# A change to a kernel

A Trainium2 kernel in raw Bass. Each change is traced through the code before it is run; then its result is given, and at the end why.

## The inputs

From the reference program:

~~~python
kernel_name = 'mk_flamingo_gated_d4_seqx_r8_b01a31'
~~~

The reference program's inputs, by name, type and shape:

~~~text
x: float32 [2, 512, 128]
ctx_768: float32 [2, 154, 96]
mask_1x1xSxS2_bk0: bool [1, 1, 512, 154]
g_xattn: float32 [4]
g_ffn: float32 [4]
L0_xattn_Wq: float32 [128, 1024]
L0_xattn_Wk: float32 [96, 1024]
L0_xattn_Wv: float32 [96, 1024]
L0_xattn_Wo: float32 [1024, 128]
L0_xattn_bo: float32 [128]
L0_ffn_weight: float32 [128, 128]
L0_ffn_bias: float32 [128]
L1_xattn_ln_gamma: float32 [128]
L1_xattn_ln_beta: float32 [128]
L1_xattn_Wq: float32 [128, 1024]
L1_xattn_Wkv: float32 [96, 2048]
L1_xattn_Wo: float32 [1024, 128]
L1_xattn_bo: float32 [128]
L1_ffn_sim_matrix: float32 [128, 16]
L1_ffn_gates: float32 [16]
L1_ffn_q_proj: float32 [16, 128, 64]
L1_ffn_k_proj: float32 [16, 128, 64]
L1_ffn_v_proj: float32 [16, 128, 64]
L1_ffn_o_proj: float32 [16, 64, 128]
L2_xattn_Wq: float32 [128, 128]
L2_xattn_Wk: float32 [128, 96]
L2_xattn_Wv: float32 [128, 96]
L2_xattn_Wo: float32 [128, 128]
L2_xattn_bo: float32 [128]
L2_ffn_shared_up: float32 [2, 64, 128]
L2_ffn_shared_down: float32 [2, 128, 64]
L2_ffn_routed_up: float32 [16, 64, 128]
L2_ffn_routed_down: float32 [16, 128, 64]
L2_ffn_router_w: float32 [16, 128]
L3_xattn_w_q: float32 [128, 128]
L3_xattn_b_q: float32 [128]
L3_xattn_w_k: float32 [96, 128]
L3_xattn_b_k: float32 [128]
L3_xattn_w_v: float32 [96, 128]
L3_xattn_b_v: float32 [128]
L3_xattn_w_o: float32 [128, 128]
L3_xattn_b_o: float32 [128]
L3_ffn_W_r: float32 [128, 128]
L3_ffn_W_k: float32 [128, 128]
L3_ffn_W_v: float32 [128, 128]
L3_ffn_mu_r: float32 [128]
L3_ffn_mu_k: float32 [128]
~~~

## The kernel

This version passes the check below. Parts that the changes do not touch are left out, as marked.

~~~python
import numpy as np
import concourse.bass as bass
from concourse import mybir
from concourse.alu_op_type import AluOpType as ALU
F32 = mybir.dt.float32
BF16 = mybir.dt.bfloat16
F16 = mybir.dt.float16
FP8 = mybir.dt.float8e4
U8 = mybir.dt.uint8
ACT = mybir.ActivationFunctionType
AX = mybir.AxisListType
P = 128
B, SEQ, C = 2, 512, 128
TILES = B * SEQ // P
TPB = SEQ // P
KEYS, KPAD = 154, 160
KREM = KPAD - P
CTX = 96
NE = 16
# ... lines 20 to 24 left out
UNITS = [h // 4 for h in HEADS]
UNIT0 = [TILES * sum(UNITS[:l]) for l in range(4)]
# ... lines 27 to 31 left out
    at = 0
# ... lines 33 to 53 left out
def build(nc, x, w128, w96, rows, mask, cf32, cbf, out):
    def sb(name, shape, dt=F32):
        return nc.alloc_sbuf_tensor(name, shape, dt)
# ... lines 57 to 60 left out
    X = sb("X", [P, TILES, C])
# ... lines 62 to 70 left out
    half = sb("half", [P, 1])
    G = [sb(f"G{s}", [P, B, 16, KEYS]) for s in range(2)]
    VOM = [sb(f"VOM{s}", [P, B, 16, C]) for s in range(2)]
    VOR = [sb(f"VOR{s}", [P, B, 4, C]) for s in range(2)]
    WOM = sb("WOM", [P, 5, 4 * C])
    KT = sb("KT", [P, 2, B, KPAD])
    VT = sb("VT", [P, 2, B, KPAD])
# ... lines 78 to 100 left out
    w8T = sb("w8T", [P, C], BF16)
    u16 = sb("u16", [P, 2, C], F16)
    ub = sb("ub", [P, 2, C])
# ... lines 104 to 110 stand in the diff
    T3 = sb("T3", [96, 2, SEQ], BF16)
    t3a = sb("t3a", [NE, SEQ])
    t3b = sb("t3b", [NE, SEQ], BF16)
    q1 = sb("q1", [64, SEQ])
    k1 = sb("k1", [64, SEQ])
    v1 = sb("v1", [P, TPB, 64])
# ... lines 117 to 122 left out
    bank = [psum[:, i, :] for i in range(8)]
    def w(name, n=None, off=0):
        at, size = W128[name]
        at += GROUP_SHIFT[max(i for i in range(4) if at >= GROUP_AT[i])]
        return w128_sb[:, at + off:at + off + (size if n is None else n)]
    def wc(name, n=None, off=0):
        at, size = W96[name]
        return w96_sb[0:CTX, at + off:at + off + (size if n is None else n)]
    at = W96["wk0"][0]
    ys, PC, PCT, ge = (w96_sb[:, at + i * 2 * SEQ:at + (i + 1) * 2 * SEQ].rearrange("p (s n) -> p s n", s=2) for i in range(4))
    def row(name):
        at, size = ROWS[name]
        return rows_sb[:, at:at + size]
    ident = cf_sb[:, 0:P]
# ... lines 137 to 147 left out
    names = ("warm_ready", "setup_pool", "mask_ready", "tgh_ready", "tg_ready", "botg_ready", "w8_step", "w8_ready",
             "kv_psum", "kt_sb", "vt_sb", "g_psum", "g_sb", "vo_psum", "vom_sb", "vor_sb", "wom_sb",
             "stats", "mvs", "ves", "rstds", "lnout", "fstats", "fmvs", "fves", "frstds", "flnout", "f0_upd", "f3_upd", "rwt_sb", "xt_psum", "xt_sb", "q_psum", "q_sb",
# ... lines 151 to 157 stand in the diff
    def ln_index(l, t, second=False):
        return [0, 8, 24, 32][l] + (2 * t + second if l == 1 else t)
    def dve_ln_stats(dve, n, src):
# ... lines 161 to 163 left out
    def pool_ln(pool, n):
        pool.wait_ge(S["mvs"], n + 1)
        pool.tensor_scalar(ve[:, n % 2, :], mv[:, n % 2, 1:2], LN_EPS, 1.0, ALU.add, ALU.mult).then_inc(S["ves"], 1)
        pool.wait_ge(S["ves"], n + 1)
        pool.tensor_tensor(rstd[:, n % 2, :], ve[:, n % 2, :], half[:, :], ALU.pow).then_inc(S["rstds"], 1)
    def dve_ln_apply(dve, n, src, dst):
        dve.wait_ge(S["rstds"], n + 1)
        dve.tensor_scalar(dst, src, mv[:, n % 2, 0:1], rstd[:, n % 2, :], ALU.subtract, ALU.mult).then_inc(S["lnout"], 1)
    def dve_f_stats(dve, l, t):
# ... lines 173 to 177 left out
        dve.bn_stats(st6f[:, n % 2, :], X[:, t, :]).then_inc(S["fstats"], 1)
        dve.wait_ge(S["fstats"], n + 1)
        dve.bn_aggr(mvf[:, n % 2, :], st6f[:, n % 2, :]).then_inc(S["fmvs"], 1)
    def pool_f_ln(pool, l, t):
        n = TILES * l + t
        pool.wait_ge(S["fmvs"], n + 1)
        pool.tensor_scalar(vef[:, n % 2, :], mvf[:, n % 2, 1:2], LN_EPS, 1.0, ALU.add, ALU.mult).then_inc(S["fves"], 1)
        pool.wait_ge(S["fves"], n + 1)
        pool.tensor_tensor(rstdf[:, n % 2, :], vef[:, n % 2, :], half[:, :], ALU.pow).then_inc(S["frstds"], 1)
    def dve_f_apply(dve, l, t):
# ... lines 188 to 194 left out
        dve.tensor_scalar(xf[:, n % 2, :], X[:, t, :], mvf[:, n % 2, 0:1], rstdf[:, n % 2, :], ALU.subtract, ALU.mult).then_inc(S["flnout"], 1)
    bank6_read = [(S["vom_sb"], 16)]
    def bank6(pe, sem_name, count):
        pe.wait_ge(*bank6_read[0])
        bank6_read[0] = (S[sem_name], count)
    KV0 = [0, 8, 16, 17, 18]
    WARM, WARM2 = 12, 2
    warm = sb("warm", [P, 512], BF16)
    HEAD2 = 8
    def pe_pre16(pe):
        def kv(n):
            l, blk = divmod(n, HEAD2)
# ... lines 207 to 214 left out
        for i in range(WARM):
            pe.matmul(bank[7][:, :], warm[:, 0:P], warm[:, :], start=True, stop=True)
        kv(0)
        for i in range(WARM2):
            pe.matmul(bank[7][:, :], warm[:, 0:P], warm[:, :], start=True, stop=True)
        for n in range(2 * HEAD2):
            l, blk = divmod(n, HEAD2)
            if l == 0 and blk % 4 == 0:
                pe.wait_ge(in_w0[blk // 4], 32)
            elif blk == 0:
# ... lines 225 to 228 left out
            for j in range(2):
                r = slice(64 * j, 64 * j + 64)
                mm = pe.matmul(bank[2 + j][:, 0:B * KEYS], w(f"wqT{l}", 128, 128 * blk)[r, :], KT[r, n % 2, :, 0:KEYS],
                               start=True, stop=True)
            mm.then_inc(S["g_psum"], 1)
# ... lines 234 to 245 left out
            for b in range(B):
                for j in range(2):
                    r = slice(64 * j, 64 * j + 64)
                    q = 32 * (2 * (blk % 2) + j)
                    mm = pe.matmul(bank[5 + 2 * j][q:q + 32, b * C:(b + 1) * C], VT[r, n % 2, b, P:KPAD],
                                   w(f"wo{l}", 128, 128 * blk)[r, :], start=True, stop=True)
            mm.then_inc(S["vo_psum"], 1)
# ... lines 253 to 278 left out
    def dve_setup(dve):
        dve.wait_ge(in_mask, 16)
        dve.tensor_scalar(maskb[:, :, :], mask_u8[:, :, :], -LOWEST, LOWEST, ALU.mult, ALU.add).then_inc(S["mask_ready"], 1)
# ... lines 282 to 286 left out
        dve.tensor_scalar(wt[2][:, 0:NE], sg[:, :], 1.0, None, ALU.add).then_inc(S["sg_1"], 1)
# ... lines 288 to 305 left out
        dve.tensor_tensor(w8T[:, :], wt[0][:, :], wt[1][:, :], ALU.add).then_inc(S["w8_ready"], 1)
# ... lines 307 to 335 left out
    def pe_pre1_unit(pe, l, k):
# ... lines 337 to 345 left out
        for j in range(4):
            mm = pe.matmul(bank[3][32 * j:32 * j + 32, 0:C], VT[:, n % 2, b, P:KPAD], WOM[:, WOM0[l] + g, j * C:(j + 1) * C], start=True, stop=True)
        mm.then_inc(S["vo_psum"], 1)
# ... lines 349 to 359 left out
    def pool_pre1_wo(pool):
        pool.wait_ge(in_w[3], 16)
        for l in (2, 3):
            hm = hm2 if l == 2 else hm3
            for g in range(UNITS[l]):
                last = pool.tensor_tensor(WOM[:, WOM0[l] + g, :].rearrange("p (h c) -> p h c", h=4),
# ... lines 366 to 368 left out
    def dve_pre1_kv(dve, l):
# ... lines 370 to 372 left out
        if l == 3:
            dve.tensor_scalar(VT[:, n % 2, :, :], vsrc, w("bv3"), None, ALU.add).then_inc(S["vt_sb"], 1)
        else:
            dve.tensor_copy(VT[:, n % 2, :, :], vsrc).then_inc(S["vt_sb"], 1)
    def pool_pre1_g(pool, l):
# ... lines 378 to 380 left out
        for b in range(B):
            last = pool.tensor_tensor(G[l % 2][:, b, 0:HEADS[l], :],
# ... lines 383 to 393 left out
    def pre1(eng, kind, b, i):
        part, l, k = PRE1[(b, i)]
        if kind == "pe" and i == START:
            eng.wait_ge(S["ys_ready"], (NE + 8) * b + NE)
# ... lines 398 to 411 left out
    def pe_scores(pe, l, t, g):
        u = UNIT0[l] + UNITS[l] * t + g
        a = TILES * l + t
        pe.wait_ge(S["exps"], u + 1)
        if g == 0:
            pe.wait_ge(S["q_sb"] if l >= 2 else S["xt_sb"], (a + 1) if l < 2 else (a - 2 * TILES + 1))
# ... lines 418 to 422 left out
        for i in range(2):
            dst = sview(u)[i][:, 0:2 * KEYS]
            h = 4 * g + 2 * i
            mm = pe.matmul(dst, lhs, G[l % 2][:, t // TPB, h:h + 2, :], start=True, stop=(l != 1))
            if l == 1:
                mm = pe.matmul(dst, identb, maskb[:, t % TPB, :].unsqueeze(1).to_broadcast([P, 2, KEYS]),
                               start=False, stop=True)
        mm.then_inc(S["scores"], 1)
    def dve_max(dve, l, t, g):
        u = UNIT0[l] + UNITS[l] * t + g
        dve.wait_ge(S["scores"], u + 1)
        dve.wait_ge(S["exps"], u + 1)
        last = dve.tensor_reduce((nmr if l == 1 else nm)[:, u % 2, :].rearrange("p (i h) -> p i h", i=2),
                                 psum[:, 2 * (u % 2):2 * (u % 2) + 2, 0:2 * KEYS].rearrange("p i (h k) -> p i h k", h=2), AX.X, ALU.max, negate=True)
        if l == 1:
            last.then_inc(S["rawmax"], 1)
            dve.wait_ge(S["rawmax"], u - UNIT0[1] + 1)
            last = dve.tensor_scalar(nm[:, u % 2, :], nmr[:, u % 2, :], MASKED_ROW, None, ALU.min)
        last.then_inc(S["negmax"], 1)
    def act_exp(act, l, t, g, half):
        u = UNIT0[l] + UNITS[l] * t + g
        if half == 0:
# ... lines 445 to 447 left out
        for j in (2 * half, 2 * half + 1):
            a = act.activation(E[:, u % 2, j, 0:KEYS], sview(u)[j // 2][:, (j % 2) * KEYS:(j % 2 + 1) * KEYS], ACT.Exp,
                               bias=nm[:, u % 2, j:j + 1], accum_out=rs[:, u % 2, j:j + 1])
        if half == 1:
            a.then_inc(S["exps"], 1)
    def dve_norm(dve, l, t, g):
        u = UNIT0[l] + UNITS[l] * t + g
        dve.wait_ge(S["exps"], u + 3)
# ... lines 456 to 458 left out
        r = rr[:, u % 2, :].unsqueeze(2)
        dve.tensor_tensor(NM[:, u % 2, :, :], E[:, u % 2, :, 0:P], r.to_broadcast([P, 4, P]), ALU.mult)
        dve.tensor_tensor(NR[:, u % 2, :, 0:KEYS - P], E[:, u % 2, :, P:KEYS], r.to_broadcast([P, 4, KEYS - P]), ALU.mult).then_inc(S["probs"], 1)
    def pe_turn(pe, l, t, g):
        u = UNIT0[l] + UNITS[l] * t + g
# ... lines 464 to 470 stand in the diff
    def act_pt(act, l, t, g):
        u = UNIT0[l] + UNITS[l] * t + g
        act.wait_ge(S["pt_psum"], u + 3)
        act.wait_ge(S["pv"], u + 1)
        act.activation(PT[:, u % 2, :, :], psum[:, 4:6, :].rearrange("p b q -> p (b q)")[:, 0:5 * P].rearrange("p (j q) -> p j q", j=5), ACT.Copy).then_inc(S["pt_sb"], 1)
    def pe_pv(pe, l, t, g):
        u = UNIT0[l] + UNITS[l] * t + g
# ... lines 478 to 485 left out
        pe.wait_ge(S["pt_sb"], u + 3)
# ... lines 487 to 492 left out
    def pool_xbias(pool, l, t):
# ... lines 494 to 497 left out
        pool.tensor_tensor(X[:, t, :], X[:, t, :], bo_tg[:, l, :], ALU.add).then_inc(S["xbias"], 1)
    def dve_xupd(dve, l, t):
        a = TILES * l + t
        dve.wait_ge(S["pv"], 2 + UNIT0[l] + UNITS[l] * (t + 1))
        dve.wait_ge(S["xbias"], a + 1)
        dve.scalar_tensor_tensor(X[:, t, :], bank[7][:, 0:C], tg[:, l:l + 1], X[:, t, :],
                                 ALU.mult, ALU.add).then_inc(S["xupd"], 1)
# ... lines 505 to 533 left out
    def pe_xT(pe, l, t):
# ... lines 535 to 538 left out
        pe.transpose(bank[6][:, 0:P], xn[:, t % 2, :], ident).then_inc(S["xt_psum"], 1)
    def act_xT(act, l, t):
        a = TILES * l + t
        act.wait_ge(S["xt_psum"], a + 3)
        if l < 2:
            if a >= 2:
                act.wait_ge(S["scores"], UNIT0[l] + UNITS[l] * t - UNITS[l] if t >= 1 else UNIT0[l] - UNITS[l - 1])
        elif a - 2 * TILES >= 2:
            act.wait_ge(S["q_psum"], a - 2 * TILES - 1)
        src = bank[6][:, 0:P]
        if l == 1:
            act.activation(xT[:, t % 2, :], src, ACT.Identity, bias=w("beta"), scale=w("gamma")).then_inc(S["xt_sb"], 1)
# ... lines 551 to 564 stand in the diff
    def act_q(act, l, t):
        if l < 2:
            return
        q = TILES * (l - 2) + t
        act.wait_ge(S["q_psum"], q + 1)
        if q >= 2:
            act.wait_ge(S["scores"], UNIT0[l] + UNITS[l] * (t - 1) if t >= 1 else UNIT0[l] - UNITS[l - 1])
        src = qbank(l, t)
        if l == 3:
            act.activation(qT[:, t % 2, :], src, ACT.Identity, bias=bq_s[:, :], scale=SCALE[l]).then_inc(S["q_sb"], 1)
        else:
            act.activation(qT[:, t % 2, :], src, ACT.Copy, scale=SCALE[l]).then_inc(S["q_sb"], 1)
    bq_s = sb("bq_s", [P, 1])
# ... lines 578 to 591 stand in the diff
                if kind == "act":
                    ((nothing, nothing, nothing, act_xT) if l == 1 else (nothing, nothing, act_xT, act_q))[p](eng, l, tile)
    def attention(layers, eng, kind, first, last):
        us = [(l, t, g) for l in layers for t in range(TILES) for g in range(UNITS[l])]
        n = len(us)
        per = UNITS[layers[0]]
        for i in range(first, n + last):
            if kind != "dve":
                prepare(eng, kind, layers, i)
                for at, l in enumerate(layers):
                    ahead(eng, kind, l, i - at * TILES * per)
                    gate(eng, kind, l, 0, i - at * TILES * per)
# ... lines 604 to 611 stand in the diff
                    pe_f3_v(eng, tile_at(3, i, 7))
                if 3 <= i < n + 3:
                    pe_pv(eng, *us[i - 3])
            if kind == "act":
                if 0 <= i < n:
# ... lines 617 to 624 stand in the diff
                if 4 <= i < n + 4 and us[i - 4][2] == per - 1:
                    dve_xupd(eng, *us[i - 4][0:2])
                prepare(eng, kind, layers, i)
                for at, l in enumerate(layers):
                    ahead(eng, kind, l, i - at * TILES * per)
                if 0 <= i < n:
                    dve_max(eng, *us[i])
                if 1 <= i < n + 1:
                    dve_norm(eng, *us[i - 1])
                for at, l in enumerate(layers):
                    gate(eng, kind, l, 0, i - at * TILES * per)
# ... lines 636 to 645 stand in the diff
        at = GATE[(l, b)]
        m = 2 * (l - 1) + b
        if i == at["norm"] and kind == "pool" and l == 1:
            pool_f1_norm(eng, b)
        if i == at["logits"] and kind == "pe":
            pe_logits(eng, l, b)
        if kind == "dve":
            for part, when in enumerate(at["a"]):
                if i == when and l == 1:
                    dve_gate1a(eng, b, part)
                elif i == when:
                    dve_gate2a(eng, b)
            for part, when in enumerate(at["b"]):
                if i == when and l == 1:
                    dve_gate1b(eng, b)
                elif i == when:
                    dve_gate2b(eng, b, part)
        if i == at["exp"] and kind == "act":
            (act_gate1 if l == 1 else act_gate2)(eng, b)
        if i == at["turn"]:
            if kind == "pe":
                pe_rwT(eng, m)
            if kind == "act":
                act_rwT(eng, m)
            if kind == "pool" and m != 2:
                pool_t3(eng, m)
        if i == at["place"] and kind == "dve":
            (dve_t3 if m == 2 else dve_t3_place)(eng, m)
# ... lines 674 to 676 left out
    def ahead(eng, kind, l, i):
        per = UNITS[l]
        def tile(at):
            return tile_at(l, i, at)
        if kind == "dve" and tile(0) is not None:
            dve_f_stats(eng, l, tile(0))
        if kind == "pool" and tile(0) is not None:
            pool_f_ln(eng, l, tile(0))
        if kind == "dve" and tile(1) is not None:
            dve_f_apply(eng, l, tile(1))
            if l == 0:
                dve_f0_fp8(eng, tile(1))
        turn = tile([5, 3, 2, 2][l])
        if kind == "pe" and turn is not None:
            (pe_f0_turn if l == 0 else pe_y)(eng, l, turn)
        if kind == "act" and turn is not None:
            (act_f0 if l == 0 else act_y)(eng, l, turn)
        if l == 0 and tile(6) is not None:
            if kind == "pe":
                pe_f0(eng, tile(6))
            if kind == "dve":
                dve_f0_out(eng, tile(6))
        if l == 1:
            sim_norm(eng, kind, i)
        if l == 3 and kind == "dve":
            if tile(8) is not None:
                dve_f3_out(eng, tile(8))
            if tile(6) is not None:
                dve_f3_square(eng, tile(6))
            if tile(3) is not None:
                dve_f3_mix(eng, tile(3))
        if l == 3 and kind == "pe" and tile(5) is not None:
            pe_f3_rk(eng, tile(5))
        if l == 3 and kind == "act" and tile(5) is not None:
            act_f3(eng, tile(5))
    def sim_norm(eng, kind, i):
        if kind == "dve" and i == 3:
            eng.wait_ge(in_w[2], 16)
            eng.tensor_tensor(wt[1][:, 0:NE], w("sim"), w("sim"), ALU.mult).then_inc(S["sim_sq"], 1)
            eng.memset(wt[0][:, :], 1.0).then_inc(S["sim_sq"], 1)
        if kind == "pe" and i == 4:
            eng.wait_ge(S["sim_sq"], 2)
            bank6(eng, "sim_ve", 1)
            eng.matmul(bank[6][:, 0:NE], wt[0][:, :], wt[1][:, 0:NE], start=True, stop=True).then_inc(S["sim_psum"], 1)
        if kind == "dve" and i == 4:
            eng.wait_ge(S["sim_psum"], 1)
            eng.memset(wt[3][:, 0:NE], -0.5)
            eng.tensor_scalar(wt[2][:, 0:NE], bank[6][:, 0:NE], 1e-24, None, ALU.max).then_inc(S["sim_ve"], 1)
        if kind == "pool" and i == 4:
            eng.wait_ge(S["sim_ve"], 1)
            eng.tensor_tensor(simN[:, :], wt[2][:, 0:NE], wt[3][:, 0:NE], ALU.pow).then_inc(S["sim_pw"], 1)
        if kind == "dve" and i == 6:
            eng.wait_ge(S["sim_pw"], 1)
            eng.tensor_tensor(simN[:, :], simN[:, :], w("sim"), ALU.mult).then_inc(S["sim_ready"], 1)
    def dve_f0_fp8(dve, t):
        dve.wait_ge(S["flnout"], t + 1)
        dve.tensor_copy(x8[:, t % 2, :], xf[:, t % 2, :], saturate=False).then_inc(S["f8"], 1)
# ... lines 734 to 737 left out
    def dve_f0_out(dve, t):
# ... lines 739 to 741 left out
        dve.tensor_tensor(ub[:, t % 2, :], u16[:, t % 2, :], row("ffn_bias"), ALU.add).then_inc(S["f0_b"], 1)
        dve.wait_ge(S["f0_b"], t + 1)
        dve.scalar_tensor_tensor(X[:, t, :], ub[:, t % 2, :], tg[:, 4:5], X[:, t, :], ALU.mult, ALU.add).then_inc(S["f0_upd"], 1)
# ... lines 745 to 760 left out
    def pe_y(pe, l, t):
# ... lines 762 to 764 left out
        pe.transpose(bank[6][:, 0:P], xf[:, t % 2, :], ident).then_inc(S["y_psum"], 1)
    def act_y(act, l, t):
# ... lines 767 to 769 left out
        act.activation(YT[:, b, 1 + i * P:1 + (i + 1) * P], bank[6][:, 0:P], ACT.Copy).then_inc(S["y_sb"], 1)
# ... lines 771 to 777 left out
    def pe_logits(pe, l, b):
# ... lines 779 to 783 left out
        bank6(pe, "gate", GATE_READ[m])
        for i in range(TPB):
            mm = pe.matmul(bank[6][:, i * NE:(i + 1) * NE], YT[:, b, 1 + i * P:1 + (i + 1) * P], weights, start=True, stop=True)
        mm.then_inc(S["lg_psum"], 1)
    GATE_READ = [1, 14, 28, 34]
    def pe_rwT(pe, m):
# ... lines 790 to 796 stand in the diff
        if m >= 1:
            act.wait_ge(S["t3_ready"], m)
# ... lines 799 to 803 left out
    def pool_t3(pool, m):
# ... lines 805 to 810 left out
        pool.tensor_tensor(t3a[:, :], t3c[:, :], t3h[:, :], ALU.subtract).then_inc(S["t3_pool"], 1)
# ... lines 812 to 814 left out
        pool.tensor_tensor(t3l[:, :], t3a[:, :], t3b[:, :], ALU.subtract).then_inc(S["t3_pool"], 1)
    def dve_t3_place(dve, m):
        dve.wait_ge(S["t3_pool"], 4 * [0, 1, 2, 2][m] + 4)
        if T3_READ[m]:
            dve.wait_ge(S["r_psum"], T3_READ[m])
# ... lines 820 to 822 left out
    def dve_t3(dve, m):
        dve.wait_ge(S["rwt_sb"], m + 1)
        dve.wait_ge(S["r_psum"], T3_READ[m])
# ... lines 826 to 828 left out
        dve.tensor_tensor(t3a[:, :], t3c[:, :], t3b[:, :], ALU.subtract).then_inc(S["t3_step"], 1)
# ... lines 830 to 833 left out
        dve.tensor_tensor(T3[64:64 + NE, m % 2, :], t3a[:, :], t3b[:, :], ALU.subtract).then_inc(S["t3_ready"], 1)
# ... lines 835 to 840 left out
    def gate_links(dve, at):
        step = [at]
        def link(ins):
            step[0] += 1
            ins.then_inc(S["gate"], 1)
            dve.wait_ge(S["gate"], step[0])
        return link
    def dve_gate1a(dve, b, part):
        link = gate_links(dve, 13 * b + (0, 3, 6)[part])
        lg, _, rp, fb, hard = (gt[i][:, :, :] for i in range(5))
        if part == 0:
# ... lines 852 to 857 left out
            link(dve.tensor_scalar(gt[6][:, :, :], lg, 0.0, None, ALU.max))
        if part == 1:
            for i in range(TPB):
                last = dve.max(m8[:, i, :], gt[0][:, i, :])
            link(last)
            link(dve.tensor_copy(mr[:, :, 0:2], m8[:, :, 0:2]))
            for i in range(TPB):
                last = dve.match_replace(gt[2][:, i, :], mr[:, i, :], gt[0][:, i, :], -3e38)
            link(last)
        if part == 2:
            link(dve.tensor_scalar(col[0][:, :, :], m8[:, :, 0:1], 0.0, None, ALU.is_le))
            link(dve.tensor_scalar(fb, rp, -1e38, None, ALU.is_lt))
            link(dve.tensor_tensor(rp, fb, col[0][:, :, :].to_broadcast([P, TPB, NE]), ALU.mult))
            link(dve.tensor_scalar(hard, lg, 0.0, None, ALU.is_gt))
            link(dve.tensor_tensor(fb, rp, hard, ALU.add))
    def dve_gate1b(dve, b):
        link = gate_links(dve, 13 * b + 11)
        ex, fb, wgt = (gt[i][:, :, :] for i in (1, 3, 5))
        dve.wait_ge(S["gate_act"], b + 1)
        link(dve.tensor_tensor(wgt, fb, ex, ALU.mult))
# ... lines 878 to 884 stand in the diff
    R1 = NE + 8
    def rbank(r):
        return bank[2 + r % 2]
    def pe_select(pe, r, sel, t3):
        pe.wait_ge(S["t3_ready"], t3)
        if r >= 2:
# ... lines 891 to 896 stand in the diff
                ahead(eng, kind, 1, 4 * TILES + 4 + e)
# ... lines 898 to 903 stand in the diff
        for e in range(NE):
            if e + 1 < NE:
                pe_select(pe, r0 + e + 1, sel1[:, e + 1, :], b + 1)
            if b == 0:
# ... lines 908 to 920 stand in the diff
            dve.wait_ge(S["r_psum"], r + 1)
            if NE * b + e >= 2:
                dve.wait_ge(S["qkv_psum"], NE * b + e - 1)
            dve.tensor_tensor(ys[:, e % 2, :], YT[:, b, 1:], rbank(r)[:, :], ALU.mult).then_inc(S["ys_ready"], 1)
            if b == 0:
# ... lines 926 to 942 stand in the diff
        pe.matmul(cbank(k)[:, i * P:(i + 1) * P], identb, causal, start=False, stop=True).then_inc(S["cs"], 1)
    def pe_f1_attn(pe, b):
        pre1(pe, "pe", b, START)
        pe_f1_scores(pe, b, 0)
        for i in range(TPB):
# ... lines 948 to 950 left out
            pe.wait_ge(S["cexp"], k + 1)
            if k >= 1:
                pe.wait_ge(S["ct_sb"], k)
            for j in range(i + 1):
                mm = pe.transpose(bank[1][:, j * P:(j + 1) * P], PC[:, k % 2, j * P:(j + 1) * P], ident)
            mm.then_inc(S["ct_psum"], 1)
            pre1(pe, "pe", b, i)
            pe.wait_ge(S["ct_sb"], k + 1)
            if k >= 1:
                pe.wait_ge(S["adup_ready"], k)
            for j in range(i + 1):
                mm = pe.matmul(bank[7][:, 0:64], PCT[:, k % 2, j * P:(j + 1) * P], v1[:, j, :], start=(j == 0), stop=(j == i))
            mm.then_inc(S["ca_psum"], 1)
# ... lines 964 to 967 left out
    def pe_f1_turn(pe, b, i):
        k = TPB * b + i
        pe.wait_ge(S["adup_ready"], k + 1)
        bank6(pe, "at_sb", k + 1)
        pe.transpose(bank[6][:, 0:P], adup[:, :, :], ident).then_inc(S["at_psum"], 1)
    def dve_f1_attn(dve, b):
        def tile_max(i):
            k = TPB * b + i
            dve.wait_ge(S["cs"], k + 1)
            dve.tensor_reduce(col[3][:, i, :], cbank(k)[:, 0:(i + 1) * P], AX.X, ALU.max, negate=True).then_inc(S["cmax"], 1)
        pre1(dve, "dve", b, START)
        tile_max(0)
        for i in range(TPB):
# ... lines 981 to 984 left out
            dve.wait_ge(S["cexp"], k + 1)
            dve.reciprocal(col[2][:, i, :], col[1][:, i, :]).then_inc(S["cr"], 1)
            dve.wait_ge(S["cr"], B + k + 1)
            dve.wait_ge(S["ca_psum"], k + 1)
            if k >= 1:
                dve.wait_ge(S["at_psum"], k)
            dve.tensor_scalar(adup[:, :, :], bank[7][:, 0:64].unsqueeze(1).to_broadcast([P, 2, 64]), col[2][:, i, :], None,
                              ALU.mult).then_inc(S["adup_ready"], 1)
        pre1(dve, "dve", b, END)
    def act_f1_attn(act, b):
        def tile_exp(i):
            k = TPB * b + i
            act.wait_ge(S["cmax"], k + 1)
            if k >= 2:
                act.wait_ge(S["ct_psum"], k - 1)
            act.activation(PC[:, k % 2, 0:(i + 1) * P], cbank(k)[:, 0:(i + 1) * P], ACT.Exp, bias=col[3][:, i, :],
                           accum_out=col[1][:, i, :]).then_inc(S["cexp"], 1)
# ... lines 1002 to 1004 left out
        act.wait_ge(S["qkv_psum"], NE * (b + 1))
        act.activation(q1[:, :], bank[4][0:64, :], ACT.Copy, scale=0.125).then_inc(S["q1_sb"], 1)
        pre1(act, "act", b, START)
        tile_exp(0)
        for i in range(TPB):
# ... lines 1010 to 1012 left out
            act.wait_ge(S["ct_psum"], k + 1)
            if k >= 2:
                act.wait_ge(S["ca_psum"], k - 1)
            act.activation(PCT[:, k % 2, 0:(i + 1) * P], bank[1][:, 0:(i + 1) * P], ACT.Copy).then_inc(S["ct_sb"], 1)
# ... lines 1017 to 1021 left out
    def pe_f1_out(pe, b):
# ... lines 1023 to 1026 left out
        for e in range(8):
            if e + 1 < 8:
                pe_select(pe, r0 + e + 1, sel2[:, e + 1, :], b + 1)
            pe.wait_ge(S["ys_ready"], r0 + e + 1)
            if e == 0 and b >= 1:
                pe.wait_ge(S["xupd"], XDONE["a1"] + b)
            for i in range(TPB):
                mm = pe.matmul(bank[5][:, i * C:(i + 1) * C], ys[:, e % 2, i * P:(i + 1) * P], w("o", 128, 128 * e),
                               start=(e == 0 and i == 0), stop=(e == 7), skip_group_check=True)
            mm.then_inc(S["o_psum"], 1)
    def dve_f1_out(dve, b):
        for e in range(8):
            r = R1 * b + NE + e
            dve.wait_ge(S["r_psum"], r + 1)
            if e == 0:
                dve.wait_ge(S["at_sb"], TPB * (b + 1))
# ... lines 1043 to 1048 stand in the diff
        dve.scalar_tensor_tensor(X[:, TPB * b:TPB * (b + 1), :], bank[src][:, :].rearrange("p (t c) -> p t c", t=TPB),
                                 tg[:, gate:gate + 1], X[:, TPB * b:TPB * (b + 1), :], ALU.mult, ALU.add).then_inc(S["xupd"], 1)
    def dve_gate2a(dve, b):
# ... lines 1052 to 1055 left out
        link(dve.tensor_reduce(col[0][:, :, 0], lgp, AX.X, ALU.max))
        link(dve.tensor_tensor(gt[0][:, :, :], lgp, col[0][:, :, :].to_broadcast([P, TPB, NE]), ALU.subtract))
    def dve_gate2b(dve, b, part):
        m = 2 + b
        link = gate_links(dve, 26 + 6 * b + (2, 4)[part])
        if part == 0:
            dve.wait_ge(S["gate_act"], m + 1)
            link(dve.tensor_reduce(col[1][:, :, 0], gt[1][:, :, :], AX.X, ALU.add))
            dve.reciprocal(col[2][:, :, :], col[1][:, :, :]).then_inc(S["cr"], 1)
            dve.wait_ge(S["cr"], 10 + b + 1)
            link(dve.tensor_tensor(gt[2][:, :, :], gt[1][:, :, :], col[2][:, :, :].to_broadcast([P, TPB, NE]), ALU.mult))
        if part == 1:
            for i in range(TPB):
                last = dve.max(m8[:, i, :], gt[2][:, i, :])
            link(last)
            link(dve.tensor_copy(mr[:, :, 0:4], m8[:, :, 0:4]))
            for i in range(TPB):
# ... lines 1073 to 1084 stand in the diff
            if n >= 2:
                pe.wait_ge(S["gelu_ready"], n - 1)
            pe.matmul(bank[n % 2][:, :], w("up", 128, 128 * k), YT[:, b, 1:], start=True, stop=True).then_inc(S["up_psum"], 1)
        def down(k):
            n = NUP * b + k
            if k == 0:
                pe.wait_ge(S["gelu_ready"], n + 1)
                if b >= 1:
                    pe.wait_ge(S["xupd"], XDONE["a2"] + b)
                src = ge[:, n % 2, :]
            else:
                pe.wait_ge(S["ys_ready"], R2 + 8 * b + k)
                src = ys[:, (8 * b + k - 1) % 2, :]
            for i in range(TPB):
                mm = pe.matmul(bank[5][:, i * C:(i + 1) * C], src[:, i * P:(i + 1) * P], w("down", 128, 128 * k),
# ... lines 1100 to 1112 stand in the diff
            act.wait_ge(S["up_psum"], n + 1)
            if n >= 2:
                p = n - 2
                if p % NUP == 0:
                    act.wait_ge(S["o_psum"], 16 + p + 1)
                else:
# ... lines 1119 to 1126 stand in the diff
            dve.wait_ge(S["gelu_ready"], NUP * b + k + 1)
            q = 8 * b + k - 1
            if q >= 2:
                dve.wait_ge(S["o_psum"], 16 + NUP * ((q - 2) // 8) + (q - 2) % 8 + 2)
# ... lines 1131 to 1136 stand in the diff
    def dve_f3_mix(dve, t):
        b, i = divmod(t, TPB)
        dve.wait_ge(S["y_sb"], 2 * TILES + t + 1)
        if t >= 2:
            dve.wait_ge(S["f3_rk"], t - 1)
        before, now = YT[:, b, i * P:(i + 1) * P], YT[:, b, 1 + i * P:1 + (i + 1) * P]
        dve.tensor_scalar(PC[:, t % 2, 0:C], before, omr[:, 0:1], None, ALU.mult)
        dve.tensor_scalar(PC[:, t % 2, C:2 * C], before, omr[:, 1:2], None, ALU.mult).then_inc(S["f3_a"], 1)
        dve.wait_ge(S["f3_a"], t + 1)
        dve.scalar_tensor_tensor(ys[:, t % 2, 0:C], now, w("muR"), PC[:, t % 2, 0:C], ALU.mult, ALU.add)
        dve.scalar_tensor_tensor(ys[:, t % 2, C:2 * C], now, w("muK"), PC[:, t % 2, C:2 * C], ALU.mult, ALU.add).then_inc(S["f3_b"], 1)
# ... lines 1148 to 1164 left out
    def pe_f3_v(pe, t):
# ... lines 1166 to 1170 left out
        pe.matmul(bank[7][:, C:2 * C], ge[:, t % 2, C:2 * C], w("wv"), start=(t + 2 >= TILES), stop=True,
                  skip_group_check=True).then_inc(S["f3_v"], 1)
    def dve_f3_out(dve, t):
        dve.wait_ge(S["f3_v"], t + 1)
        dve.scalar_tensor_tensor(PCT[:, t % 2, C:2 * C], PCT[:, t % 2, 0:C], 1.0, bank[7][:, C:2 * C], ALU.add, ALU.mult).then_inc(S["f3_u"], 1)
        dve.wait_ge(S["f3_u"], t + 1)
        dve.scalar_tensor_tensor(X[:, t, :], PCT[:, t % 2, C:2 * C], tgh[:, :], X[:, t, :], ALU.mult, ALU.add).then_inc(S["f3_upd"], 1)
    with nc.Block() as block:
        @block.sync
        def _(sp):
# ... lines 1181 to 1198 left out
            sp.dma_start(X[:, :, :], x.rearrange("b (t p) c -> p (b t) c", p=P)).then_inc(in_x, 16)
# ... lines 1200 to 1205 left out
            for upto in (TPB, TILES - 1, TILES):
                sp.wait_ge(S["f3_upd"], upto)
                sp.dma_start(out.rearrange("b (t p) c -> p (b t) c", p=P)[:, done:upto, :], X[:, done:upto, :]).then_inc(out_done, 16)
# ... lines 1209 to 1211 left out
        def _(pool):
            pool.memset(half[:, :], -0.5)
# ... lines 1214 to 1216 left out
            pool.memset(YT[:, :, 0:1], 0.0)
            pool.memset(mr[:, :, :], 3e38).then_inc(S["setup_pool"], 1)
            pool.wait_ge(S["setup_pool"], 1)
            attention([0, 1], pool, "pool", -4, 4)
# ... lines 1221 to 1230 stand in the diff
            act.dma_start(cf_sb[:, :], cf32).then_inc(in_c, 16)
            act.dma_start(mask_u8[:, :, :], mask.rearrange("(t p) k -> p t k", p=P)).then_inc(in_mask, 16)
            act.sem_inc(S["exps"], 2)
            act.sem_inc(S["pt_sb"], 2)
            act_pre16(act)
            act.wait_ge(S["setup_pool"], 1)
            attention([0, 1], act, "act", -4, 4)
# ... lines 1238 to 1248 stand in the diff
            dve.sem_inc(S["xupd"], 2)
            dve_pre16(dve)
            dve.wait_ge(S["setup_pool"], 1)
            attention([0, 1], dve, "dve", -2, 4)
            for b in range(B):
                dve_f1_ys(dve, b)
                if b == 0:
                    dve.wait_ge(in_w[3], 16)
                    dve.tensor_scalar(omr[:, 0:1], w("muR"), -1.0, 1.0, ALU.mult, ALU.add)
                    dve.tensor_scalar(omr[:, 1:2], w("muK"), -1.0, 1.0, ALU.mult, ALU.add)
                    dve.tensor_scalar(bq_s[:, :], w("bq3"), SCALE[3], None, ALU.mult)
# ... lines 1260 to 1269 stand in the diff
            pe.sem_inc(S["pv"], 2)
            pe.sem_inc(S["xt_psum"], 2)
            pe_pre16(pe)
            pe.wait_ge(in_c, 32)
            attention([0, 1], pe, "pe", -4, 4)
            for b in range(B):
# ... lines 1276 to 1285 stand in the diff
    up = np.concatenate([f("L2_ffn_shared_up"), f("L2_ffn_routed_up")]).reshape(18 * 64, C)
    down = np.concatenate([f("L2_ffn_shared_down"), f("L2_ffn_routed_down")]).transpose(0, 2, 1).reshape(18 * 64, C)
    colv = lambda k: f(k).reshape(P, 1)
    parts = {
# ... lines 1290 to 1293 left out
        "qk": np.concatenate([f("L1_ffn_q_proj"), f("L1_ffn_k_proj")], 2).transpose(1, 0, 2).reshape(C, -1),
# ... lines 1295 to 1300 left out
        "router": f("L2_ffn_router_w").T, "up": up.T,
        "down": down.reshape(9, 128, C).transpose(1, 0, 2).reshape(128, -1),
# ... lines 1303 to 1327 left out
    at = 2 * P + NE * P
# ... lines 1329 to 1342 left out
~~~

## The check

Each version is built for the chip and then run in the instruction-level simulator with its race detector on. The run must end, and the outputs must be finite and agree with the reference within bounds. A version can fail by a data race, a semaphore race, a deadlock, NaN or inf, wrong values, a read of memory that it has not written, or a refusal by the build. The simulator fills memory that was never written with NaN and refuses most reads of bytes that still belong to an earlier tile. The race detector takes semaphore waits and drains, with what follows from them, as order. Queue order serves between TensorE's matmuls and transposes, except in the row-tile case below; on another engine it does not order a compute instruction's write after an earlier compute instruction's read, whatever the distance. It also counts as data races, when nothing orders them, two engines on one PSUM bank and 32-partition quadrant, reads included; two matmuls from different row tiles of one tiling mode into one bank and quadrant; and two Pool instructions in which different Q7 cores both read or both write the same 16 partitions, the cores being counted from each operand's start partition. A wait on an engine's compute instruction covers its earlier compute instructions. Most reads of SBUF or PSUM bytes last written under another tensor's name are refused, padding included.

## Change 1, to the kernel above

~~~diff
--- before.py
+++ after.py
@@ -104,7 +104,8 @@
     YT = sb("YT", [P, B, 1 + SEQ])
     simN = sb("simN", [P, NE])
     sg = sb("sg", [P, NE])
-    gt = [sb(f"gt{i}", [P, TPB, NE]) for i in range(8)]
+    gt = [sb(f"gt{i}", [P, TPB, NE]) for i in range(7)]
+    RW = [sb(f"RW{i}", [P, TPB, NE]) for i in range(2)]
     m8 = sb("m8", [P, TPB, 8])
     mr = sb("mr", [P, TPB, 8])
     col = [sb(f"col{i}", [P, TPB, 1]) for i in range(4)]
@@ -151,7 +152,7 @@
              "scores", "rawmax", "negmax", "exps", "recips", "probs", "pt_psum", "pt_sb", "pv", "xbias", "xupd",
              "f8", "f8b", "f8t_psum", "f8t_sb", "f0_psum", "f0_16", "f0_b",
              "y_psum", "y_sb", "sq", "sqs", "rns", "lg_psum", "gate", "gate_act", "rw_ready", "rwt_psum", "t3_step", "t3_pool", "t3_ready",
-             "r_psum", "ys_ready", "qkv_psum", "qkv_sb", "q1_sb", "k1_sb", "cs", "cmax", "cexp", "cnorm", "ct_psum", "ct_sb", "ca_psum", "cr", "adup_ready",
+             "r_psum", "ys_ready", "qkv_psum", "v_psum", "v_mul", "v_sb", "q1_sb", "k1_sb", "cs", "cmax", "cexp", "cnorm", "ct_psum", "ct_sb", "ca_psum", "cr", "adup_ready",
              "at_psum", "at_sb", "o_psum", "sim_sq", "sim_psum", "sim_ve", "sim_pw", "sim_ready", "sg_e", "sg_1", "sg_ready",
              "up_psum", "gelu_ready", "f3_a", "f3_b", "f3_rk", "f3_th", "f3_relu", "f3_k2", "f3_v", "f3_u")
     S = {n: sem(n) for n in names}
@@ -464,7 +465,7 @@
         pe.wait_ge(S["probs"], u + 1)
         pe.wait_ge(S["pt_sb"], u + 2)
         if l == 2:
-            pe.wait_ge(S["q_sb"], min(t + 3, TILES))
+            pe.wait_ge(S["q_sb"], min(t + 4, TILES))
         for j in range(4):
             pe.transpose(bank[4][:, j * P:(j + 1) * P], NM[:, u % 2, j, :], ident)
         pe.transpose(bank[5][:, 0:P], NR[:, u % 2, :, :], ident).then_inc(S["pt_psum"], 1)
@@ -551,14 +552,14 @@
         else:
             act.activation(xT[:, t % 2, :], src, ACT.Copy).then_inc(S["xt_sb"], 1)
     def qbank(l, t):
-        return bank[5][:, P:2 * P] if l == 2 and t >= 1 else bank[6][:, 0:P]
+        return bank[5][:, P:2 * P] if l == 2 and t >= 2 else bank[6][:, 0:P]
     def pe_q(pe, l, t):
         if l < 2:
             return
         pe.wait_ge(S["xt_sb"], TILES * l + t + 1)
-        if l == 2 and t >= 1:
+        if l == 2 and t >= 2:
             pe.wait_ge(S["q_sb"], t)
-            pe.wait_ge(S["pt_sb"], UNIT0[2] + 2 + max(t - 3, 0))
+            pe.wait_ge(S["pt_sb"], UNIT0[2] + 2 + max(t - 4, 0))
         else:
             bank6(pe, "q_sb", TILES * (l - 2) + t + 1)
         pe.matmul(qbank(l, t), w(f"wq{l}"), xT[:, t % 2, :], start=True, stop=True).then_inc(S["q_psum"], 1)
@@ -578,14 +579,14 @@
     def prepare(eng, kind, layers, i):
         per = UNITS[layers[0]]
         for p in ([i % 4] if per == 4 else (3, 2, 1, 0)):
-            at, tile = divmod(i // 4 + 1 if per == 4 else i + 4 - p, TILES)
+            at, tile = divmod(i // 4 + 1 if per == 4 else i + 5 - p, TILES)
             if 0 <= at < len(layers):
                 l = layers[at]
                 if kind == "dve":
                     (dve_a_stats, dve_a_apply, dve_a_apply2, nothing)[p](eng, l, tile)
                 if kind == "pool" and p == 0:
                     pool_a(eng, l, tile)
-                if l == 2 and p == 3 and tile >= 1:
+                if l == 2 and p == 3 and tile >= 2:
                     continue
                 if kind == "pe":
                     ((nothing, nothing, nothing, pe_xT) if l == 1 else (nothing, nothing, pe_xT, pe_q))[p](eng, l, tile)
@@ -604,8 +605,8 @@
             if kind == "pe":
                 if 0 <= i < n:
                     pe_scores(eng, *us[i])
-                if layers == [2] and 1 <= i + 1 < TILES:
-                    pe_q(eng, 2, i + 1)
+                if layers == [2] and 2 <= i + 2 < TILES:
+                    pe_q(eng, 2, i + 2)
                 if 2 <= i < n + 2:
                     pe_turn(eng, *us[i - 2])
                 if 3 in layers and tile_at(3, i, 7) is not None:
@@ -617,8 +618,8 @@
                     act_exp(eng, *us[i], half=0)
                 if 2 <= i < n + 2:
                     act_pt(eng, *us[i - 2])
-                if layers == [2] and 1 <= i + 1 < TILES:
-                    act_q(eng, 2, i + 1)
+                if layers == [2] and 2 <= i + 2 < TILES:
+                    act_q(eng, 2, i + 2)
                 if 0 <= i < n:
                     act_exp(eng, *us[i], half=1)
             if kind == "dve":
@@ -636,10 +637,10 @@
     def nothing(eng, l, t):
         pass
     GATE = {1: (24, 26, 28), 2: (10, 11, 12)}
-    GATE = {(1, 0): dict(norm=22, logits=24, a=(24, 25, 26), exp=26, b=(28,), turn=30, place=33),
+    GATE = {(1, 0): dict(norm=22, logits=24, a=(24, 25, 26), exp=26, b=(28,), turn=31, place=34),
             (1, 1): dict(norm=0, logits=4, a=(4, 5, 6), exp=7, b=(9,), turn=11, place=15),
             (2, 0): dict(norm=0, logits=11, a=(11,), exp=12, b=(12, 12), turn=13, place=13),
-            (2, 1): dict(norm=0, logits=0, a=(0,), exp=1, b=(2, 3), turn=5, place=7)}
+            (2, 1): dict(norm=0, logits=0, a=(0,), exp=0, b=(2, 3), turn=5, place=7)}
     def gate(eng, kind, l, b, i):
         if (l, b) not in GATE:
             return
@@ -790,7 +791,7 @@
         pe.wait_ge(S["rw_ready"], m + 1)
         bank6(pe, "rwt_sb", m + 1)
         for i in range(TPB):
-            mm = pe.transpose(bank[6][0:NE, i * P:(i + 1) * P], gt[7][:, i, :], ident)
+            mm = pe.transpose(bank[6][0:NE, i * P:(i + 1) * P], RW[m % 2][:, i, :], ident)
         mm.then_inc(S["rwt_psum"], 1)
     def act_rwT(act, m):
         act.wait_ge(S["rwt_psum"], m + 1)
@@ -878,7 +879,7 @@
         link(dve.tensor_reduce(col[1][:, :, 0], wgt, AX.X, ALU.add))
         dve.reciprocal(col[2][:, :, :], col[1][:, :, :]).then_inc(S["cr"], 1)
         dve.wait_ge(S["cr"], b + 1)
-        dve.tensor_tensor(gt[7][:, :, :], wgt, col[2][:, :, :].to_broadcast([P, TPB, NE]), ALU.mult).then_inc(S["rw_ready"], 1)
+        dve.tensor_tensor(RW[b][:, :, :], wgt, col[2][:, :, :].to_broadcast([P, TPB, NE]), ALU.mult).then_inc(S["rw_ready"], 1)
     def act_gate1(act, b):
         act.wait_ge(S["gate"], 13 * b + 3)
         act.activation(gt[1][:, :, :], gt[6][:, :, :], ACT.Exp).then_inc(S["gate_act"], 1)
@@ -891,6 +892,12 @@
             pe.wait_ge(S["ys_ready"], r - 1)
         pe.matmul(rbank(r)[:, :], sel, T3[:, (t3 - 1) % 2, :], start=True, stop=True).then_inc(S["r_psum"], 1)
     A1_REST = 3
+    def first2(eng, kind, b, e):
+        if b == 1 and e in (5, 7, 9, 11):
+            prepare(eng, kind, [2], (e - 5) // 2 - 5)
+    def first3(eng, kind, b, k):
+        if b == 1 and k in (2, 4, 6, 7):
+            prepare(eng, kind, [3], (2, 4, 6, 7).index(k) - 4)
     def rest1(eng, kind):
         for e in range(NE):
             if e < A1_REST:
@@ -898,6 +905,31 @@
             gate(eng, kind, 1, 1, e)
             if kind == "pool" and e == A1_REST:
                 pool_pre1_wo(eng)
+    V_STEPS = (0, 1, 1, 2, 3)
+    def pe_f1_v(pe, b, i, half):
+        k = TPB * b + i
+        if k == 0:
+            pe.wait_ge(S["exps"], 2 + UNIT0[2])
+        elif i == 0:
+            pe.wait_ge(S["ct_sb"], TPB * b)
+            pe.wait_ge(S["cexp"], TPB * b)
+        if k:
+            pe.wait_ge(S["v_mul"], 2 * k - 1 + half)
+        pe.matmul(bank[half][:, :], YT[:, b, 1 + i * P:1 + (i + 1) * P], w("v", 512, 512 * half), start=True, stop=True).then_inc(S["v_psum"], 1)
+    def dve_f1_v(dve, b, i, part):
+        k = TPB * b + i
+        by_expert = PC.rearrange("p s n -> p (s n)").rearrange("p (e d) -> p e d", e=NE)
+        if part < 2:
+            dve.wait_ge(S["v_psum"], 2 * k + part + 1)
+            if b and i == 0:
+                dve.wait_ge(S["ct_psum"], TPB * b)
+                dve.wait_ge(S["ca_psum"], TPB * b)
+            experts = slice(8 * part, 8 * part + 8)
+            dve.tensor_tensor(by_expert[:, experts, :], bank[part].rearrange("p (e d) -> p e d", e=8),
+                              RW[b][:, i, experts].unsqueeze(2).to_broadcast([P, 8, 64]), ALU.mult).then_inc(S["v_mul"], 1)
+        else:
+            dve.wait_ge(S["v_mul"], 2 * k + 2)
+            dve.tensor_reduce(v1[:, i, :], by_expert.rearrange("p e d -> p d e"), AX.X, ALU.add).then_inc(S["v_sb"], 1)
     def pe_f1_qkv(pe, b):
         r0 = R1 * b
         pe_select(pe, r0, sel1[:, 0, :], b + 1)
@@ -908,13 +940,13 @@
                 if e < A1_REST:
                     ahead(pe, "pe", 1, 4 * TILES + 4 + e)
                 gate(pe, "pe", 1, 1, e)
+            first2(pe, "pe", b, e)
             pe.wait_ge(S["ys_ready"], r0 + e + 1)
             y = ys[:, e % 2, :]
-            pe.matmul(bank[4][:, :], w("qk", 128, 128 * e), y, start=(e == 0), stop=(e == NE - 1))
-            for i in range(TPB):
-                mm = pe.matmul(bank[5][:, i * 64:(i + 1) * 64], y[:, i * P:(i + 1) * P], w("v", 64, 64 * e),
-                               start=(e == 0 and i == 0), stop=(e == NE - 1), skip_group_check=True)
-            mm.then_inc(S["qkv_psum"], 1)
+            pe.matmul(bank[4][:, :], w("qk", 128, 128 * e), y, start=(e == 0), stop=(e == NE - 1)).then_inc(S["qkv_psum"], 1)
+            for half in range(2):
+                if e % TPB == V_STEPS[half]:
+                    pe_f1_v(pe, b, e // TPB, half)
     def dve_f1_ys(dve, b):
         for e in range(NE):
             r = R1 * b + e
@@ -926,17 +958,26 @@
                 if e < A1_REST:
                     ahead(dve, "dve", 1, 4 * TILES + 4 + e)
                 gate(dve, "dve", 1, 1, e)
+            first2(dve, "dve", b, e)
+            if b == 1 and e == 0:
+                dve_f1_done(dve, 0)
+            for part in range(3):
+                i, r = divmod(e - V_STEPS[2 + part], TPB)
+                if r == 0 and i >= 0:
+                    dve_f1_v(dve, b, i, part)
+        for part in range(3):
+            if V_STEPS[2 + part] >= TPB:
+                dve_f1_v(dve, b, TPB - 1, part)
         dve.wait_ge(S["qkv_psum"], NE * (b + 1))
         dve.wait_ge(S["q1_sb"], b + 1)
         dve.tensor_copy(k1[:, :], bank[4][64:128, :]).then_inc(S["k1_sb"], 1)
-        dve.tensor_copy(v1[:, :, :], bank[5][:, 0:TPB * 64].rearrange("p (t d) -> p t d", t=TPB)).then_inc(S["qkv_sb"], 1)
     def cbank(k):
         return bank[4 * (k % 2)]
     def pe_f1_scores(pe, b, i):
         k = TPB * b + i
         pe.wait_ge(S["k1_sb"], b + 1)
         if i == 1:
-            pe.wait_ge(S["qkv_sb"], b + 1)
+            pe.wait_ge(S["v_sb"], TPB * (b + 1))
         if k >= 2:
             pe.wait_ge(S["cexp"], k - 1)
         pe.matmul(cbank(k)[:, 0:(i + 1) * P], q1[:, i * P:(i + 1) * P], k1[:, 0:(i + 1) * P], start=True, stop=False)
@@ -1043,6 +1084,9 @@
             if e >= 2:
                 dve.wait_ge(S["o_psum"], 8 * b + e - 1)
             dve.tensor_tensor(ys[:, e % 2, :], aT[:, :], rbank(r)[:, :], ALU.mult).then_inc(S["ys_ready"], 1)
+        if b == 1:
+            dve_f1_done(dve, 1)
+    def dve_f1_done(dve, b):
         dve.wait_ge(S["o_psum"], 8 * (b + 1))
         dve_xupd_batch(dve, b, 5)
     def dve_xupd_batch(dve, b, gate, src=5):
@@ -1073,12 +1117,16 @@
                 last = dve.match_replace(gt[3][:, i, :], mr[:, i, :], gt[2][:, i, :], 0.0)
             last.then_inc(S["cnorm"], 1)
             dve.wait_ge(S["cnorm"], b + 1)
-            dve.tensor_tensor(gt[7][:, :, :], gt[2][:, :, :], gt[3][:, :, :], ALU.subtract).then_inc(S["rw_ready"], 1)
+            dve.tensor_tensor(RW[b][:, :, :], gt[2][:, :, :], gt[3][:, :, :], ALU.subtract).then_inc(S["rw_ready"], 1)
     def act_gate2(act, b):
         act.wait_ge(S["gate"], 26 + 6 * b + 2)
         act.activation(gt[1][:, :, :], gt[0][:, :, :], ACT.Exp).then_inc(S["gate_act"], 1)
     R2 = 2 * R1
     NUP = 9
+    def rest2(eng, kind):
+        for i in (TILES + 5, TILES + 6):
+            ahead(eng, kind, 2, i)
+            gate(eng, kind, 2, 0, i)
     def pe_f2(pe, b):
         def up(k):
             n = NUP * b + k
@@ -1100,13 +1148,21 @@
                                start=(k == 0 and i == 0), stop=(k == NUP - 1), skip_group_check=True)
             mm.then_inc(S["o_psum"], 1)
         up(0)
+        if b == 0:
+            up(1)
+            rest2(pe, "pe")
         for k in range(NUP):
             if k + 1 < NUP:
-                up(k + 1)
+                if b or k:
+                    up(k + 1)
+                if k == 0:
+                    down(0)
                 pe_select(pe, R2 + 8 * b + k, sel2[:, k, :], 2 + b + 1)
-            down(k)
+            if k:
+                down(k)
             if b == 0:
                 gate(pe, "pe", 2, 1, k)
+            first3(pe, "pe", b, k)
     def act_f2(act, b):
         for k in range(NUP):
             n = NUP * b + k
@@ -1119,8 +1175,13 @@
                     act.wait_ge(S["ys_ready"], R2 + 8 * (p // NUP) + p % NUP)
             act.activation(ge[:, n % 2, :], bank[n % 2][:, :], ACT.Gelu).then_inc(S["gelu_ready"], 1)
             if b == 0:
+                if k == 0:
+                    rest2(act, "act")
                 gate(act, "act", 2, 1, k)
+            first3(act, "act", b, k)
     def dve_f2(dve, b):
+        if b == 0:
+            rest2(dve, "dve")
         for k in range(1, NUP):
             r = R2 + 8 * b + k - 1
             dve.wait_ge(S["r_psum"], r + 1)
@@ -1131,6 +1192,7 @@
             dve.tensor_tensor(ys[:, q % 2, :], ge[:, (NUP * b + k) % 2, :], rbank(r)[:, :], ALU.mult).then_inc(S["ys_ready"], 1)
             if b == 0:
                 gate(dve, "dve", 2, 1, k - 1)
+            first3(dve, "dve", b, k - 1)
         dve.wait_ge(S["o_psum"], 16 + NUP * (b + 1))
         dve_xupd_batch(dve, b, 6)
     omr = sb("omr", [P, 2])
@@ -1221,10 +1283,15 @@
             rest1(pool, "pool")
             pool_pre1_g(pool, 2)
             pool_pre1_g(pool, 3)
-            attention([2], pool, "pool", -4, 7)
+            for e in range(NE):
+                first2(pool, "pool", 1, e)
+            attention([2], pool, "pool", -1, 5)
+            rest2(pool, "pool")
             for k in range(NUP):
                 gate(pool, "pool", 2, 1, k)
-            attention([3], pool, "pool", -4, 12)
+            for k in range(NUP):
+                first3(pool, "pool", 1, k)
+            attention([3], pool, "pool", 0, 12)
         @block.scalar
         def _(act):
             act.dma_start(rows_sb[:, :], rows.to_broadcast([P, NROWS])).then_inc(in_rows, 16)
@@ -1238,11 +1305,13 @@
             for b in range(B):
                 if b == 0:
                     rest1(act, "act")
+                for e in range(NE):
+                    first2(act, "act", b, e)
                 act_f1_attn(act, b)
-            attention([2], act, "act", -4, 7)
+            attention([2], act, "act", -1, 5)
             for b in range(B):
                 act_f2(act, b)
-            attention([3], act, "act", -4, 12)
+            attention([3], act, "act", 0, 12)
         @block.vector
         def _(dve):
             dve.memset(warm[:, :], 0.0).then_inc(S["warm_ready"], 1)
@@ -1260,10 +1329,10 @@
                 dve_f1_attn(dve, b)
                 dve_f1_out(dve, b)
             dve.memset(mr[:, :, :], -1.0)
-            attention([2], dve, "dve", -4, 7)
+            attention([2], dve, "dve", -1, 5)
             for b in range(B):
                 dve_f2(dve, b)
-            attention([3], dve, "dve", -4, 12)
+            attention([3], dve, "dve", 0, 12)
         @block.tensor
         def _(pe):
             pe.sem_inc(S["pt_psum"], 2)
@@ -1276,10 +1345,10 @@
                 pe_f1_qkv(pe, b)
                 pe_f1_attn(pe, b)
                 pe_f1_out(pe, b)
-            attention([2], pe, "pe", -4, 7)
+            attention([2], pe, "pe", -1, 5)
             for b in range(B):
                 pe_f2(pe, b)
-            attention([3], pe, "pe", -4, 12)
+            attention([3], pe, "pe", 0, 12)
 def layout(i):
     f = lambda k: np.asarray(i[k])
     w64 = lambda a: a.reshape(8, 128, a.shape[1]).transpose(1, 0, 2).reshape(128, -1)
~~~

### Trace

1. Hunks in order.
- `gt` goes from 8 to 7 tensors; `RW[0..1]` is added.
- Semaphore `qkv_sb` goes; `v_psum`, `v_mul`, `v_sb` come.
- `pe_turn` for l=2 waits `q_sb` at `min(t + 4, TILES)`; `qbank`/`pe_q` use bank 5 from t=2.
- `prepare` offset is 5 for one-unit layers; `pe_q`/`act_q` run at `i + 2`.
- `GATE`: (1,0) turn 31 and place 34; (2,1) exp goes from 1 to 0.
- `pe_rwT`, `dve_gate1b` and `dve_gate2b` use `RW`.
- `first2`, `first3`, `pe_f1_v`, `dve_f1_v` are new; V goes through banks 0/1 and `PC`.
- `pe_f1_qkv` and `dve_f1_ys` are reworked; `pe_f1_scores` waits `v_sb`.
- `dve_f1_done` is split off, and for b=0 it runs in b=1, e=0.
- `rest2` is new; `pe_f2` is reordered; `act_f2`/`dve_f2` call `rest2` and `first3`.
- Attention ranges change: [2] is -1..12, [3] starts at 0.

2. `RW` indices. `dve_gate1b` writes `RW[b]` for m=b, `dve_gate2b` writes `RW[b]` for m=2+b, and `pe_rwT` reads `RW[m % 2]`. For m=0,1,2,3 these are slots 0,1,0,1 on both sides. Every read has a writer under the same name.

3. V on the PE. For k=0, `pe.wait_ge(S["exps"], 2 + UNIT0[2])` covers the last exponential of layers 0 and 1, so banks 0 and 1 are free. For k=1, half 0 waits `v_mul` 1 (part 0 of k=0) and half 1 waits 2 (part 1). For k=7 these are 13 and 14. At b=1, i=0, `ct_sb` 4 and `cexp` 4 release banks 1 and 0. Each product is 512 fp32 columns, one bank, by `w("v", 512, 512 * half)`.

4. V on the DVE. `V_STEPS` gives parts 0,1,2 at e%4 = 1,2,3. Does the write of `PC` for tile 1 (e=5) race with the reduce of tile 0 (e=3), both on the DVE? Part 0 waits `v_psum` 3. The PE issues that matmul at e=4 after `pe.wait_ge(S["ys_ready"], r0 + e + 1)`, that is 5. The fifth `ys` write stands after the reduce in the DVE stream, so the chain covers it. The tile 3 reduce is at e=15, inside the loop, and `k1_sb` follows it. At b=1, `ct_psum` 4 and `ca_psum` 4 cover the PE reads of `PC` and `v1`. The ACT write of `PC` waits `cmax`, which the DVE issues after the reduce.

5. Name reuse: `i, r = divmod(...)` overwrites `r` in `dve_f1_ys`. The next trip sets `r = R1 * b + e` again before use. Harmless.

6. Deferred `dve_f1_done(dve, 0)`. Is `ys[:, 0]` at b=1, e=0 overwritten while the `o` matmul of e=6 reads it, now that the `o_psum` 8 wait has moved? The DVE first waits `r_psum` 25. That selector matmul is issued after all of `pe_f1_out(0)`, and matmuls complete in program order, as the Trainium skill's TensorE page states. Ordered.

7. `first2` calls `prepare` with i = -5,-4,-3,-2. With p=0 at -5, tile 0 gets its stats; at -2, tile 0 gets q. The attention loop goes on at -1 with stats for tile 4, after `dve_f1_done(dve, 1)`. The waits inside `dve_a_stats`, the `PRE1` table and the waits of `pool_pre1_g` are left out, so whether Pool reaches `first2` in time cannot be settled here.

8. `rest2` runs i = 13 and 14. The old [2] loop ended at 8+7-1 = 14 and the new one ends at 12, so no gate or `ahead` step is lost. (2,0) turn=13 and place=13 land in `rest2` on PE, ACT and DVE.

9. `GATE[(2, 1)]` exp=0. Which instructions does the ACT need at that point? In `act_f2(0)`, k=0, it waits `up_psum` 1, issues Gelu (`gelu_ready` becomes 1), runs `rest2`, then `gate(act, "act", 2, 1, 0)`. Now `i == at["exp"]` holds, so `act_gate2(act, 1)` runs `act.wait_ge(S["gate"], 26 + 6 * b + 2)`, which is `gate` >= 34.

10. Who brings `gate` to 34? Layer 1 gives 2*13 = 26, and (2,0) gives 2+2+2 to reach 32. The two links of `dve_gate2a(dve, 1)` give 33 and 34. Its only call is `gate(dve, "dve", 2, 1, k - 1)` in `dve_f2(0)` at k=1, since `a=(0,)` and attention and `rest2` pass b=0.

11. What stands before that call on the DVE? At k=1: `dve.wait_ge(S["gelu_ready"], NUP * b + k + 1)`, which is 2, then the `ys` product, then the gate. The second increment of `gelu_ready` comes from `act_f2` at k=1, after the ACT wait of step 9. Could `gelu_ready` start above 0? `down(0)` takes slot 0 at value 1 (`n + 1`), and the DVE takes slot k at k+1, so the count starts at 0. No printed line other than the Gelu increments it.

12. The cycle is closed: ACT waits for `gate` 34 from the DVE; the DVE waits for `gelu_ready` 2 from the ACT, which lies behind the ACT's wait. The PE's early `up(1)` raises `up_psum` to 2, but that does not let the ACT pass its own queue. With exp=1 the ACT issued Gelu 1 before waiting, so the old order ran.

13. Remaining: `pe_f2` b=0 issues up(0), up(1), `rest2`, down(0), select(0). `down(0)` needs `gelu_ready` 1, given before the ACT reaches `rest2`. The select needs `t3_ready` 3 from `dve_t3` in the DVE's `rest2`. Neither waits on the stuck pair, and neither frees it. `first3` uses i=-4..-1, which suits a four-unit layer 3, and it is never reached.

14. Ranking: the wait cycle of steps 9 to 12 holds on every schedule, because both waits sit in queue order on their own engines. The unseen waits of step 7 could only stop the run earlier. No race or wrong value was found ahead of it. The forecast is a deadlock in the layer 2 feed-forward of batch 0.

Verdict before the run: it deadlocks (chance of passing: 3 in 100).

### Result

The version deadlocked.

~~~text
DeadlockException: Deadlock detected!
simulate(): machine quiescent with 31 timeline(s) still parked — deadlock:
  core 0 I-1545: parked on SemWait { wait: SyncWait { sync_type: semaphore, id: 173, ant_name: Some("gate"), wait_mode: sem_ge_imm, wait_value: Some(34), wait_reg: None }, receive_overhead_ns: 8 }
  core 0 I-3797: parked on SemWait { wait: SyncWait { sync_type: semaphore, id: 209, ant_name: Some("gelu_ready"), wait_mode: sem_ge_imm, wait_value: Some(2), wait_reg: None }, receive_overhead_ns: 7 }
  core 0 I-402: parked on SemWait { wait: SyncWait { sync_type: semaphore, id: 144, ant_name: Some("rwt_sb"), wait_mode: sem_ge_imm, wait_value: Some(4), wait_reg: None }, receive_overhead_ns: 8 }
  core 0 I-6826: parked on SemWait { wait: SyncWait { sync_type: semaphore, id: 181, ant_name: Some("ys_ready"), wait_mode: sem_ge_imm, wait_value: Some(49), wait_reg: None }, receive_overhead_ns: 29 }
[cut]
~~~

## Trying a fix

Steps 9 to 12 found this fault. The message parks one instruction on `gate` 34, the wait in `act_gate2(act, 1)`, and another on `gelu_ready` 2, the wait in `dve_f2(0)` at k=1. `exp=0` set the cycle off, so the repair places the exponential behind the second Gelu.

~~~diff
--- before.py
+++ after.py
@@ -641,5 +641,5 @@
             (1, 1): dict(norm=0, logits=4, a=(4, 5, 6), exp=7, b=(9,), turn=11, place=15),
             (2, 0): dict(norm=0, logits=11, a=(11,), exp=12, b=(12, 12), turn=13, place=13),
-            (2, 1): dict(norm=0, logits=0, a=(0,), exp=0, b=(2, 3), turn=5, place=7)}
+            (2, 1): dict(norm=0, logits=0, a=(0,), exp=1, b=(2, 3), turn=5, place=7)}
     def gate(eng, kind, l, b, i):
         if (l, b) not in GATE:
~~~

With `exp=1` the ACT issues Gelu 1 before it waits for `gate` 34. `gelu_ready` 2 then lets the DVE write `ys`, raise `gate` to 34 and release the PE at `ys_ready` 49. The DVE needs `gate_act` 4 only at k=3, so no new cycle forms. No storage or count changes. The risk is a second fault in `first3` or the layer 3 start, which the stopped run never reached; their printed order looks sound. Chance of passing: 86 in 100.

The patched version passed the check.

The run confirms that the patched version finishes and agrees with the reference; it was not run on a chip. The patch cures the fault and adds no order beyond the old `exp=1`. It gives up one line of the change, the earlier exponential of gate (2,1). Keeping `exp=0` and calling `dve_gate2a(dve, 1)` before the DVE's wait for the second Gelu would likely serve too; `pe_logits` is partly left out, and no run tested that.

## Why change 1 failed

The deciding rule comes from the code: each of two increments stands, in its own engine's queue, behind a wait that needs the other, so no schedule frees them. Before the change, `exp=1` kept the ACT's wait behind the Gelu that the DVE needs. A chip would be harmed too, since the Trainium skill's hang page names an unsatisfiable set of semaphore waits as a cause of kernel hangs.

The trace in hindsight. The forecast was right, and steps 9 to 12 decided it; their counts hold. Step 7 left open whether Pool reaches `first2` in time; the failing run got as far as the layer 2 feed-forward, so nothing hung there, and the patched version finished. Step 13's "four-unit layer 3" rests on the left-out `HEADS`. The `first3` calls for batch 1, which the failing run did not reach, were run in the patched version, which passed. Step 14 reported no race or wrong value ahead of the deadlock, and the patched version showed no second fault.

To carry over. When a schedule constant moves one engine's wait earlier in a loop, find the instruction that gives the awaited count and list the waits before it on its own engine; check that none needs, directly or through another engine, an increment queued behind the moved wait.
